# A change to a kernel

A Trainium2 kernel in raw Bass. Each change is traced through the code before it is run; then its result is given, and at the end why.

## The inputs

From the reference program:

~~~python
kernel_name = 'mk_hybrid_d2_jaxref_r8_969c8b'
~~~

The reference program's inputs, by name, type and shape:

~~~text
L0_attn_a_x: float32 [16, 256, 128]
L0_attn_a_w_aq: float32 [128, 8, 128]
L0_attn_a_w_ak: float32 [128, 8, 128]
L0_attn_a_w_av: float32 [128, 8, 128]
L0_attn_a_w_ao: float32 [8, 128, 128]
L0_attn_b_W_qkv: float32 [128, 3072]
L0_attn_b_b_qkv: float32 [3072]
L0_attn_b_W_out: float32 [1024, 128]
L0_attn_b_b_out: float32 [128]
L0_ffn_ln1_w: float32 [128]
L0_ffn_ln1_b: float32 [128]
L0_ffn_w_qkv: float32 [128, 384]
L0_ffn_w_proj: float32 [128, 128]
L0_ffn_ln2_w: float32 [128]
L0_ffn_ln2_b: float32 [128]
L0_ffn_gate_w: float32 [128, 8]
L0_ffn_gate_b: float32 [8]
L0_ffn_w1: float32 [8, 128, 512]
L0_ffn_w2: float32 [8, 512, 128]
L1_attn_a_Wq: float32 [128, 128]
L1_attn_a_bq: float32 [128]
L1_attn_a_Wk: float32 [128, 128]
L1_attn_a_bk: float32 [128]
L1_attn_a_Wv: float32 [128, 128]
L1_attn_a_bv: float32 [128]
L1_attn_a_Wo: float32 [128, 128]
L1_attn_a_bo: float32 [128]
L1_attn_a_scale: float32 [1]
L1_attn_b_ln1_g: float32 [128]
L1_attn_b_ln1_b: float32 [128]
L1_attn_b_in_proj_w: float32 [128, 512]
L1_attn_b_conv_w: float32 [256, 1, 4]
L1_attn_b_conv_b: float32 [256]
L1_attn_b_x_proj_w: float32 [256, 32]
L1_attn_b_dt_proj_w: float32 [16, 256]
L1_attn_b_dt_proj_b: float32 [256]
L1_attn_b_A_log: float32 [256, 16]
L1_attn_b_D_skip: float32 [256]
L1_attn_b_out_proj_w: float32 [256, 128]
L1_attn_b_ln2_g: float32 [128]
L1_attn_b_ln2_b: float32 [128]
L1_attn_b_q_w: float32 [128, 128]
L1_attn_b_k_w: float32 [128, 32]
L1_attn_b_v_w: float32 [128, 32]
L1_attn_b_o_w: float32 [128, 128]
L1_attn_b_ln3_g: float32 [128]
L1_attn_b_ln3_b: float32 [128]
L1_attn_b_w1: float32 [128, 512]
L1_attn_b_w2: float32 [512, 128]
L1_attn_b_w3: float32 [128, 512]
L1_ffn_Wq: float32 [128, 128]
L1_ffn_bq: float32 [128]
L1_ffn_Wk: float32 [128, 128]
L1_ffn_bk: float32 [128]
L1_ffn_Wv: float32 [128, 128]
L1_ffn_bv: float32 [128]
L1_ffn_Wo: float32 [128, 128]
L1_ffn_bo: float32 [128]
L1_ffn_ln1_g: float32 [128]
L1_ffn_ln1_b: float32 [128]
L1_ffn_ln2_g: float32 [128]
L1_ffn_ln2_b: float32 [128]
L1_ffn_gate_w: float32 [128, 8]
L1_ffn_gate_b: float32 [8]
L1_ffn_W1: float32 [8, 128, 512]
L1_ffn_b1: float32 [8, 512]
L1_ffn_W2: float32 [8, 512, 128]
L1_ffn_b2: float32 [8, 128]
~~~

## The kernel

This version passes the check below. Parts that the changes do not touch are left out, as marked.

~~~python
from contextlib import ExitStack
import concourse.bass as bass
from concourse import mybir
import numpy as np
F32 = mybir.dt.float32
BF16 = mybir.dt.bfloat16
F32R = mybir.dt.float32r
ALU = mybir.AluOpType
ACT = mybir.ActivationFunctionType
AX = mybir.AxisListType
P = 128
SEQS, L, D = 16, 256, 128
TILES = SEQS * L // P
QT = L // P
# ... lines 15 to 20 left out
    def __init__(self, sem, per=1, lead=0):
        self.sem = sem
        self.per, self.lead = per, lead
    def at(self, i, k=1):
        return i * self.per + (k + self.lead)
class Chain:
    def __init__(self, eng, own, i):
        self.eng, self.own, self.i, self.n = eng, own, i, 0
    def step(self, ins):
        ins.then_inc(self.own.sem, 1)
        self.n += 1
    def settle(self):
        self.eng.wait_ge(self.own.sem, self.own.at(self.i, self.n))
# ... lines 34 to 37 left out
def allocator(nc, ctx, prefix):
# ... lines 39 to 43 left out
    def sb(name, shape, dt=F32):
        return ctx.enter_context(nc.sbuf_tensor(prefix + name, shape, dt))
    def ps(name, shape=(P, 512), dt=F32):
        return ctx.enter_context(nc.psum_tensor(prefix + name, list(shape), dt))
    def sig(name, per=1, lead=0):
        sem = nc.alloc_semaphore(prefix + name)
        held.append(sem)
        return Signal(sem, per, lead)
# ... lines 52 to 54 left out
class Norm:
    def __init__(self, sb, sig, name, tiles=GT, per=1):
# ... lines 57 to 63 left out
    def statistics(self, dve, chain, hold, src):
# ... lines 65 to 67 left out
        dve.sem_inc(hold, 1)
# ... lines 69 to 80 left out
    def on_pool(self, pool, core, i, s=0):
# ... lines 82 to 85 left out
def await_(eng, signal, count):
    if count > 0:
        eng.wait_ge(signal.sem, count)
def small_attention(nc, core, name, *, src, norms, affine, w, q_scale, bq=None, bk=None, bv=None,
                    rope=None, causal=False, finish, out_norm=None, prefetch=None):
# ... lines 91 to 96 stand in the diff
    with ExitStack() as ctx:
        sb, ps, sig = allocator(nc, ctx, name)
        S = [ps("S0", (P, 2, 512)), ps("S1", (P, 2, 512))]
        T = [ps("T0"), ps("T1")]
# ... lines 101 to 109 stand in the diff
        turn_of, place = {}, 0
        for r in ROUNDS:
            for u in range(SLOTS):
                if u in plan and 0 <= r + ahead[plan[u]] < SEQS:
                    key = plan[u], r + ahead[plan[u]]
# ... lines 115 to 123 left out
        again = sb("again", [P, QT])
        hT = sb("hT", [P, L])
# ... lines 126 to 133 stand in the diff
        maxT = sb("maxT", [16, 2, L], F32R)
        probT = [core.AW_all[:].rearrange("p (k m j q) -> p k m j q", k=QT, m=4, j=2), sb("probT", [P, QT, 4, 2, L])[:]]
        oT = sb("oT", [P, 4, L])
        rden = sb("rden", [P, QT, H])
        on = sb("on", [P, QT, D])
# ... lines 139 to 142 left out
        ove = sb("ove", [P, QT])
        orstd = sb("orstd", [P, QT])
# ... lines 145 to 153 stand in the diff
        weighed, oT_copied = sig("weighed", 2), sig("oT_copied", 2)
# ... lines 155 to 164 stand in the diff
            return 0 <= n < SEQS
        def first_query(kt):
            return P if causal and kt else 0
        def keys(qt):
            return P if causal and qt == 0 else L
# ... lines 170 to 175 left out
        class Steps:
            def __init__(self, eng, ended):
                self.eng, self.ended, self.n = eng, ended, 0
            def step(self, ins):
                ins.then_inc(self.ended.sem, 1)
                self.n += 1
            def settle(self):
                self.eng.wait_ge(self.ended.sem, self.n)
        @block.sync
# ... lines 185 to 232 stand in the diff
                own.settle()
                await_(pool, f_made, turn_of["h", n - 1] + 1 if n else 0)
                if keeps:
                    first = [core.Y[:, n * QT + t, :] for t in range(QT)]
                else:
                    first = [yn[:, t, :] for t in range(QT)]
# ... lines 239 to 255 left out
            def advance(n):
# ... lines 257 to 261 left out
                elif finish == "y_norm":
                    await_(pool, f_made, turn_of["h", n] + 1)
# ... lines 264 to 266 left out
            def part(n):
                if rope:
                    for x in range(2):
                        pool.wait_ge(f_taken.sem, turn_of["qk"[x] * 2, n] + 1)
                        own.step(pool.tensor_tensor(out=full[:, x, :], in0=rt[:, x, 0, :], in1=rt[:, x, 1, :],
                                                    op=ALU.add))
                    own.settle()
                    if q_scale != 1.0:
                        own.step(pool.tensor_scalar(full[:, 0, :], full[:, 0, :], q_scale, None, ALU.mult))
# ... lines 276 to 282 stand in the diff
                    .then_inc(parted.sem, 1)
# ... lines 284 to 296 stand in the diff
                    .then_inc(out_rstd.sem, 1)
            for r in ROUNDS:
                if inside(r):
                    part_max(r, 1)
                if inside(r + 2):
                    part(r + 2)
                if inside(r + 2) and finish in ("X_plus", "y_norm"):
                    advance(r + 2)
                if inside(r + 1):
                    part_max(r + 1, 0)
                if inside(r + 3):
                    normalise(r + 3)
                if out_norm and inside(r - 1):
# ... lines 310 to 318 stand in the diff
                x = plan.get(u)
                if x is not None and inside(r + ahead[x]):
                    n = r + ahead[x]
                    if x == "h":
                        given(n, x)
                        await_(act, f_made, turn_of["v", n - 1] + 1 if n else 0)
# ... lines 325 to 327 left out
                        else:
                            act.activation(hT[:], F[:, 0:L], ACT.Copy).then_inc(f_taken.sem, 1)
                    elif x in ("mt0", "mt1"):
                        given(n, x)
                        jp = int(x[2])
                        await_(act, max_sent[jp], max_sent[jp].at(n, 0))
                        act.activation(maxT[:, jp, :], F[0:16, 0:L], ACT.Copy).then_inc(max_copied.sem, 1)
                        act.wait_ge(max_copied.sem, max_copied.at(n, jp + 1))
                        act.sem_inc(f_taken.sem, 1)
                    elif x == "on":
                        given(n, x)
                        await_(act, f_made, turn_of["out", n - 1] + 1 if n else 0)
                        act.activation(onT[:], F[:, 0:L], ACT.Copy).then_inc(f_taken.sem, 1)
                for jp, at in ((1, 3), (0, 13)):
                    n = r - jp
                    if u == at and inside(n):
                        act.wait_ge(weighed.sem, weighed.at(n, jp + 1))
                        await_(act, f_made, turn_of["n1", n - 1] + 1 if n else 0)
                        act.activation(oT[:, 2 * jp:2 * jp + 2, :], O[:].rearrange("p (j q) -> p j q", j=2), ACT.Copy)\
                            .then_inc(oT_copied.sem, 1)
            for r in ROUNDS:
                for u in range(SLOTS):
                    if inside(r):
                        jp, kt, m = u // 8, u // 4 % 2, u % 4
                        q0 = first_query(kt)
                        act.wait_ge(turned.sem, turned.at(r, u + 1))
                        await_(act, weighed, weighed.at(r - 1, jp + 1))
# ... lines 355 to 359 left out
        def _(dve):
            own = Steps(dve, dve_step)
            def statistics(n):
# ... lines 363 to 365 left out
                await_(dve, normed, normed.at(n - 1))
# ... lines 367 to 370 left out
            def maximum(n, a):
                jp, qt, half = a // 4, a // 2 % 2, a % 2
                dve.wait_ge(scored.sem, scored.at(n, a + 1))
                await_(dve, max_parted, max_parted.at(n - 1, jp + 1))
# ... lines 375 to 377 left out
            def after_slot(r, u):
                x = plan.get(u)
                if x is not None and inside(r + ahead[x]):
                    n = r + ahead[x]
                    if x == "qk":
                        dve.wait_ge(f_made.sem, turn_of[x, n] + 1)
                        await_(dve, parted, parted.at(n - 1))
# ... lines 385 to 388 left out
                    elif x in ("qq", "kk"):
# ... lines 390 to 392 left out
                        await_(dve, parted, parted.at(n - 1))
# ... lines 394 to 398 left out
                    elif x == "v":
                        dve.wait_ge(f_made.sem, turn_of[x, n] + 1)
                        await_(dve, weighed, weighed.at(n - 3, 2))
                        dst = Vp[:, n % 3, :, :, 0:DH]
                        got = F[:, 0:L].rearrange("p (t h d) -> p t h d", t=QT, h=H)
                        if bv is not None:
                            dve.tensor_tensor(out=dst, in0=got,
                                              in1=bv[:].rearrange("p (h d) -> p h d", h=H)[:, None]
                                              .to_broadcast([P, QT, H, DH]), op=ALU.add).then_inc(f_taken.sem, 1)
                        else:
                            dve.tensor_copy(dst, got).then_inc(f_taken.sem, 1)
                    elif x in ("n0", "n1"):
# ... lines 411 to 413 left out
                        await_(dve, f_made, turn_of["on", n - 1] + 1 if n else 0)
# ... lines 415 to 421 left out
            def finish_out(n):
# ... lines 423 to 425 left out
                if finish != "y_norm":
                    await_(dve, normed, normed.at(n))
# ... lines 428 to 441 left out
            def finish_norm(n):
                for t in range(QT):
                    own.step(dve.scalar_tensor_tensor(out=fin[:, t, :], in0=fin[:, t, :], scalar=omv[:, t, 0:1],
                                                      in1=out_norm[0], op0=ALU.subtract, op1=ALU.mult))
                own.settle()
                dve.wait_ge(out_rstd.sem, out_rstd.at(n))
                dve.wait_ge(advanced.sem, advanced.at(n))
                for t in range(QT):
                    own.step(dve.scalar_tensor_tensor(out=core.Y[:, n * QT + t, :], in0=fin[:, t, :],
                                                      scalar=orstd[:, t:t + 1], in1=core.Y[:, n * QT + t, :],
# ... lines 452 to 458 stand in the diff
            own.settle()
            for r in ROUNDS:
                for u in range(SLOTS):
                    if u % 2 == 0 and inside(r + 1):
# ... lines 463 to 469 left out
        def _(pe):
            def claim(x, n):
                await_(pe, f_taken, turn_of[x, n])
            def piece(x, n):
# ... lines 474 to 478 left out
                elif x == "qk" or x == "qq" or x == "kk":
                    pe.wait_ge(f_taken.sem, turn_of["h", n] + 1)
                    claim(x, n)
                    both = {"qk": ("q", "k"), "qq": ("q", "qr"), "kk": ("k", "kr")}[x]
# ... lines 483 to 488 left out
                elif x in ("mt0", "mt1"):
                    jp = int(x[2])
                    pe.wait_ge(max_parted.sem, max_parted.at(n, jp + 1))
# ... lines 492 to 500 left out
                elif x == "on":
                    claim(x, n)
                    for t in range(QT):
                        ins = pe.transpose(F[:, tile(t)], on[:, t, :], core.ident[:])
# ... lines 505 to 508 left out
                ins.then_inc(f_made.sem, 1)
# ... lines 510 to 516 stand in the diff
                    for b in range(2):
# ... lines 518 to 534 stand in the diff
                    pe.matmul(bank[:].rearrange("p (j q) -> p j q", j=2)[:, :, tile(kt)], core.ident16[:],
# ... lines 536 to 545 stand in the diff
                if j2 == 0:
                    await_(pe, oT_copied, oT_copied.at(n, jp))
                for kt in range(QT):
                    q0 = first_query(kt)
                    for g in range(4):
                        ins = pe.matmul(O[32 * g:32 * g + 32, j2 * L + q0:(j2 + 1) * L],
# ... lines 552 to 568 left out
def wide_attention(nc, core, name, *, heads_per_step, w, w_loaded, rope=None, bq=None, bk=None, bv=None,
                   q_scale=1.0, slopes=None, bo=None, prefetch=None):
    STEPS = 8
    AHEAD = 2
    HS = heads_per_step
    DH = P // HS
    SLOTS = 4
    US = 2 * HS
    UNITS = STEPS * US
    W0, W1 = P, 2 * P
    WIDE = W0 + W1
# ... lines 580 to 585 left out
    for w_ in range(UNITS):
# ... lines 587 to 592 left out
    with ExitStack() as ctx:
        sb, ps, sig = allocator(nc, ctx, name)
        F = [ps("F0"), ps("F1")]
        S = [ps("S0"), ps("S1")]
        T = ps("T")
# ... lines 598 to 606 left out
        biased = sb("biased", [P, 2, WIDE]) if slopes else None
# ... lines 608 to 631 left out
        turned = sig("turned", UNITS, 4)
# ... lines 633 to 638 left out
        parts = ((0, W0), (W0, WIDE))
        def bank(x, m):
# ... lines 641 to 652 left out
        def _(sp):
# ... lines 654 to 656 left out
        def _(pool):
            if rope:
                for x in "qk":
                    pool.sem_inc(ready[x].sem, ready[x].lead)
# ... lines 661 to 687 left out
        def _(act):
            for g in (taken["h"], exped, oT_copied, yT_copied) + (() if rope else (taken["k"],)) \
                    + ((taken["v"],) if bv is None else ()):
                act.sem_inc(g.sem, g.lead)
            if HS == 2:
                act.wait_ge(k_zeroed.sem, 1)
            def front_h(i, s):
                act.wait_ge(made["h"].sem, made["h"].at(i, s + 1))
                act.activation(hT[:], bank("h", 1)[:], ACT.Copy).then_inc(taken["h"].sem, 1)
            def evacuate(i, x, m):
                if x == "k" and not rope:
                    act.wait_ge(made["k"].sem, made["k"].at(i, m + 1))
                    act.wait_ge(scored.sem, scored.at(i, (m + 1 - SLOTS) * US))
                    for j in range(HS):
                        rows = slice(j * DH, (j + 1) * DH)
# ... lines 703 to 705 left out
                if x == "v" and bv is None:
                    act.wait_ge(made["v"].sem, made["v"].at(i, m + 1))
                    act.wait_ge(pv_done.sem, pv_done.at(i, (m + 1 - SLOTS) * US))
                    act.activation(V[:, m % SLOTS], bank("v", m)[:].rearrange("p (t d) -> p t d", t=GT),
                                   ACT.Copy).then_inc(taken["v"].sem, 1)
            def exponentials(i, w_):
                act.wait_ge(maxed.sem, maxed.at(i, w_ + 1))
                act.wait_ge(turned.sem, turned.at(i, w_ - 3))
                for n, (a, b) in enumerate(parts):
                    src = biased[:, w_ % 2, a:b] if slopes else S[w_ % 2][:, a:b]
# ... lines 716 to 718 left out
            def copy_out(i, w_):
                m = (w_ - LAG - 2) // US
                if (w_ - LAG - 2) % US == US - 1:
                    act.wait_ge(pv_done.sem, pv_done.at(i, (m + 1) * US))
                    act.wait_ge(projected.sem, projected.at(i, m - 1))
                    act.activation(oT[:, m % 2, :], O[m % 2][:], ACT.Copy).then_inc(oT_copied.sem, 1)
            def copy_y(i, s):
                act.wait_ge(projected.sem, projected.at(i, (s + 1) * STEPS))
                act.activation(yT[:], Z[:], ACT.Copy).then_inc(yT_copied.sem, 1)
# ... lines 728 to 746 left out
        def _(dve):
            if HS == 2:
                dve.memset(kT[:], 0.0).then_inc(k_zeroed.sem, 1)
            for g in (taken["q"], taken["out"], turn_copied) + ((taken["k"],) if rope else ()) \
                    + ((taken["v"],) if bv is not None else ()) + ((biased_up,) if slopes else ()):
                dve.sem_inc(g.sem, g.lead)
# ... lines 753 to 762 left out
            def front_apply(i, s):
# ... lines 764 to 766 left out
                dve.sem_inc(normed.sem, 1)
            def evacuate(i, x, m):
# ... lines 769 to 787 left out
                elif x == "v" and bv is not None:
                    cols = slice(m % STEPS * P, (m % STEPS + 1) * P)
                    dve.wait_ge(made["v"].sem, made["v"].at(i, m + 1))
                    dve.wait_ge(pv_done.sem, pv_done.at(i, (m + 1 - SLOTS) * US))
                    dve.tensor_tensor(out=V[:, m % SLOTS], in0=bank("v", m)[:].rearrange("p (t d) -> p t d", t=GT),
                                      in1=bv[:, None, cols].to_broadcast([P, GT, P]),
                                      op=ALU.add).then_inc(taken["v"].sem, 1)
            def maximum(i, w_):
                dve.wait_ge(scored.sem, scored.at(i, w_ + 1))
# ... lines 797 to 803 stand in the diff
                    src = biased[:, w_ % 2]
                dve.wait_ge(exped.sem, exped.at(i, w_ - 3))
                for n, (a, b) in enumerate(parts):
                    ins = dve.tensor_reduce(out=nmax[:, w_ % 4, n:n + 1], in_=src[:, a:b], op=ALU.max,
# ... lines 808 to 812 left out
            def copy_turned(i, w_):
                dve.wait_ge(turned.sem, turned.at(i, w_ + 1))
                dve.wait_ge(pv_done.sem, pv_done.at(i, w_ - 3))
                dve.tensor_copy(probT[:, w_ % 4, :], T[:, 0:WIDE]).then_inc(turn_copied.sem, 1)
            def tail(i, s):
# ... lines 818 to 828 left out
                dve.sem_inc(hold, 1)
# ... lines 830 to 854 left out
        def _(pe):
            for g in (scored, turned, pv_done, projected):
                pe.sem_inc(g.sem, g.lead)
# ... lines 858 to 872 left out
            def project(i, x, m):
                cols = slice(m % STEPS * P, (m % STEPS + 1) * P)
# ... lines 875 to 902 left out
            def turn_unit(i, w_):
# ... lines 904 to 907 left out
                ins.then_inc(turned.sem, 1)
            def weigh(i, w_):
# ... lines 910 to 915 left out
                cols = slice(j * DH, (j + 1) * DH)
# ... lines 917 to 964 left out
def experts(nc, core, name, *, affine, normed_in, w_loaded, gate, gate_b, act_fn, top, b1=None, b2=None,
            out_norm=None, prefetch=None):
    E, FC = 8, 4
    FRONT_AT = 4
    CHOSEN_AT = 3
    with ExitStack() as ctx:
        sb, ps, sig = allocator(nc, ctx, name)
# ... lines 972 to 975 left out
        def bank(s):
# ... lines 977 to 987 left out
        pick = sb("pick", [P, 2, GT, E])
# ... lines 989 to 1014 left out
        def _(sp):
# ... lines 1016 to 1018 left out
        def _(pool):
# ... lines 1020 to 1032 left out
            for e in range(E):
                pool.wait_ge(W1_rounded.sem, e + 1)
                pool.tensor_tensor(out=W1_parts[:, 1, e, :], in0=core.W1[:, e, :], in1=W1_parts[:, 0, e, :],
                                   op=ALU.subtract).then_inc(W1_split.sem, 1)
# ... lines 1037 to 1040 left out
        def _(act):
            for g in [taken[s] for s in steps if s in ("h", "comb")] + [acted]:
                act.sem_inc(g.sem, g.lead)
# ... lines 1044 to 1051 left out
            def turn(i, last):
                for e in range(E):
# ... lines 1054 to 1065 left out
                    if e == CHOSEN_AT and top == 2:
                        act.wait_ge(made["comb"].sem, made["comb"].at(i))
                        act.activation(combT[:], bank("comb")[0:E, :], ACT.Copy).then_inc(taken["comb"].sem, 1)
# ... lines 1069 to 1073 left out
        def _(dve):
            for g in [taken[s] for s in steps if s in ("logit", "bias")] + [added]:
                dve.sem_inc(g.sem, g.lead)
# ... lines 1077 to 1168 left out
        def _(pe):
# ... lines 1170 to 1226 left out
def state_space(nc, core, name, *, affine):
# ... lines 1228 to 1233 left out
    with ExitStack() as ctx:
        sb, ps, sig = allocator(nc, ctx, name)
# ... lines 1236 to 1241 left out
        def bank(u):
# ... lines 1243 to 1260 left out
        one = sb("one", [P, 1])
# ... lines 1262 to 1277 left out
        split = sig("split")
# ... lines 1279 to 1295 left out
        def _(pool):
# ... lines 1297 to 1304 left out
            for g in range(3):
                rows = sel[32 * g:32 * g + 32]
# ... lines 1307 to 1321 left out
        def _(act):
# ... lines 1323 to 1371 left out
        def _(dve):
# ... lines 1373 to 1383 left out
            def front_norm(i, s, chain, part):
# ... lines 1385 to 1388 left out
                elif part == 1:
# ... lines 1390 to 1394 left out
                    dve.sem_inc(hold, 1)
                    lns[1].statistics(dve, chain, hold, here(yn))
                else:
                    lns[1].apply(dve, chain, i, s, here(yn), here(hn))
                    chain.settle()
                    dve.sem_inc(normed.sem, 1)
            def front_tap(i, s, chain, k):
# ... lines 1402 to 1413 left out
                if k == 3:
                    dve.sem_inc(convolved.sem, 1)
            def turn(i, last):
# ... lines 1417 to 1422 left out
                dve.tensor_copy(bc[:], bank("bc")[0:32, :]).then_inc(taken["bc"].sem, 1)
# ... lines 1424 to 1428 left out
                dve.tensor_tensor(out=bc3[64:96, :], in0=left[:, 0, :], in1=left[:, 1, :], op=ALU.subtract)\
                    .then_inc(split.sem, 1)
# ... lines 1431 to 1472 left out
                dve.sem_inc(gated.sem, 1)
# ... lines 1474 to 1478 left out
            first = front_chain_of(0, 0)
# ... lines 1480 to 1485 left out
        def _(pe):
            pe.sem_inc(summed.sem, summed.lead)
# ... lines 1488 to 1510 left out
            def turn(i, last):
# ... lines 1512 to 1521 left out
                pe.wait_ge(split.sem, split.at(i))
# ... lines 1523 to 1553 left out
def gated_dense(nc, core, name, *, affine):
    FC = 4
    with ExitStack() as ctx:
        sb, ps, sig = allocator(nc, ctx, name)
# ... lines 1558 to 1580 left out
        def _(pool):
# ... lines 1582 to 1584 left out
        def _(act):
            for g in (h_taken, first_taken):
                act.sem_inc(g.sem, g.lead)
# ... lines 1588 to 1600 left out
        def _(dve):
            for g in (multiplied, out_taken):
                dve.sem_inc(g.sem, g.lead)
            def here(buf):
                return lambda t: buf[:, t, :]
            def front(i, s):
# ... lines 1607 to 1613 left out
                dve.sem_inc(normed.sem, 1)
            def turn(i, last):
# ... lines 1616 to 1629 left out
                dve.sem_inc(hold, 1)
# ... lines 1631 to 1633 left out
        def _(pe):
# ... lines 1635 to 1640 left out
            def turn(i, last):
                pe.wait_ge(h_taken.sem, h_taken.at(i))
                for f in range(FC):
                    cols = slice(f * P, (f + 1) * P)
# ... lines 1645 to 1661 left out
COLS = ("L0_ffn_ln1_w L0_ffn_ln1_b L0_ffn_ln2_w L0_ffn_ln2_b "
        "L1_attn_a_bq bq_r L1_attn_a_bk bk_r "
        "L1_attn_b_ln1_g L1_attn_b_ln1_b L1_attn_b_ln2_g L1_attn_b_ln2_b L1_attn_b_ln3_g L1_attn_b_ln3_b "
# ... lines 1665 to 1690 stand in the diff
    core.b2 = sb("b2", [8, D])
    core.bqk = sb("bqk", [P, 2, 8])
    core.W1 = sb("W1", [P, 8, 512])
    core.W2 = sb("W2", [P, 8, 4, D])
    core.AW_all = sb("AW_all", [P, 4096])
    core.AW = {x: core.AW_all[:, 1024 * n:1024 * n + 1024] for n, x in enumerate("qkvo")}
    core.in_w = sb("in_w", [P, 512])
    core.out_w = sb("out_w", [P, 2, D])
    core.x_w = sb("x_w", [P, 2, 32])
    core.dt_w = sb("dt_w", [16, 256])
    core.conv_w = sb("conv_w", [P, 2, 4])
    core.conv_b = sb("conv_b", [P, 2])
    core.dt_b = sb("dt_b", [P, 2])
    core.d_skip = sb("d_skip", [P, 2])
    core.a_log = sb("a_log", [P, 2, 16])
    core.w13 = sb("w13", [P, 2, 512])
    core.w1, core.w3 = core.w13[:, 0], core.w13[:, 1]
# ... lines 1708 to 1713 stand in the diff
    core.loaded = sig("loaded", 0)
    core.late_loaded = sig("late_loaded", 0)
    built = sig("built", 0)
    with nc.Block() as block:
        @block.sync
        def _(sp):
            sp.dma_start(core.X[:], a["x"].rearrange("(t p) d -> p t d", p=P)).then_inc(core.first_loaded.sem, 16)
            sp.dma_start(core.wide_rope, a["wide_rope"]).then_inc(core.first_loaded.sem, 16)
# ... lines 1722 to 1731 stand in the diff
                    (core.out_w[:], a["out_w"].rearrange("(c p) d -> p c d", p=P)),
                    (core.x_w[:], a["x_w"].rearrange("(c p) d -> p c d", p=P)), (core.dt_w[:], a["dt_w"]),
                    (core.conv_w[:], a["conv_w"].rearrange("(c p) k -> p c k", p=P)),
# ... lines 1735 to 1741 stand in the diff
            core.loads = n
            load_experts(sp, core, a, "l0")
            sp.wait_ge(core.first_loaded.sem, 32)
        @block.gpsimd
        def _(pool):
# ... lines 1747 to 1760 left out
def load_attention(sp, core, a, which):
    for x in "qkvo":
        sp.dma_start(core.AW[x], a[f"aw_{which}_{x}"]).then_inc(core.aw_loaded.sem, 16)
def load_wide_b(sp, core, a):
    load_attention(sp, core, a, "b")
    sp.dma_start(core.bvb, a["bvb"].rearrange("(o r) -> o r", o=1).to_broadcast([P, 1024]))\
        .then_inc(core.late_loaded.sem, 16)
    sp.wait_ge(core.late_loaded.sem, 16)
# ... lines 1769 to 1775 stand in the diff
        .then_inc(core.moe_loaded.sem, 16)
def store(nc, core, ctx, out):
    with nc.Block() as block:
        @block.sync
        def _(sp):
            base = core.loads
            sp.dma_start(out.rearrange("(t p) d -> p t d", p=P), core.X[:]).then_inc(core.loaded.sem, 16)
            sp.wait_ge(core.loaded.sem, base + 16)
def network(nc, a, out):
    core = Core()
    with ExitStack() as ctx:
        load(nc, core, ctx, a)
        def col(name):
            k = COLS.index(name)
            return core.cols[:, k:k + 1]
# ... lines 1791 to 1797 stand in the diff
                            affine=(col("L0_ffn_ln1_w"), col("L0_ffn_ln1_b")), w=sq("l", "qkvo"),
                            q_scale=8 ** -0.5, finish="y_plus", prefetch=prefetch)
# ... lines 1800 to 1802 left out
        def l0_attention_a():
            wide_attention(nc, core, "wa_", heads_per_step=1, w=aw, w_loaded=(core.aw_loaded.sem, 64),
                           rope=((wr[:, 0], wr[:, 1]), (wr[:, 2], wr[:, 3])),
                           prefetch=lambda sp: sp.wait_ge(core.loaded.sem, core.loads))
# ... lines 1807 to 1810 left out
        def l0_experts(n, prefetch=None):
            experts(nc, core, f"e0{n}_", affine=(col("L0_ffn_ln2_w"), col("L0_ffn_ln2_b")), normed_in=True,
                    w_loaded=(core.moe_loaded.sem, 32), gate=core.gates[:, 0, :], gate_b=core.gate_b[:, 0, :],
                    act_fn=ACT.Gelu_apprx_tanh, top=1, prefetch=prefetch)
        def l1_experts(n):
            experts(nc, core, f"e1{n}_", affine=None, normed_in=False, w_loaded=(core.moe_loaded.sem, 64),
                    gate=core.gates[:, 1, :], gate_b=core.gate_b[:, 1, :], act_fn=ACT.Gelu, top=2,
                    b1=core.b1, b2=core.b2, out_norm=(row("L1_ffn_ln2_g"), row("L1_ffn_ln2_b")))
        def l1_attention(n, prefetch=None):
            w = sq("a", ("q", "qr", "k", "kr", "v", "o"))
            w["bo"] = row("L1_attn_a_bo")
            small_attention(nc, core, f"l1att{n}_", src="X", norms=1, affine=None, w=w, q_scale=core.scale[:, 0:1],
                            bq=(col("L1_attn_a_bq"), col("bq_r")), bk=(col("L1_attn_a_bk"), col("bk_r")),
                            bv=row("L1_attn_a_bv"), rope=(r[:, 0], r[:, 1]), causal=True, finish="X_plus",
                            prefetch=prefetch)
# ... lines 1826 to 1840 left out
        l0_attention_a()
        l0_ffn_attention(0)
# ... lines 1843 to 1849 stand in the diff
        l1_mamba()
        grouped_attention()
# ... lines 1852 to 1854 left out
        store(nc, core, ctx, out)
def _program_inputs(inputs):
    g = {k: np.ascontiguousarray(np.asarray(v)) for k, v in inputs.items()}
    heads = np.arange(D).reshape(16, 8)
    swap = np.arange(D).reshape(-1, 2)[:, ::-1].reshape(-1)
    turn = np.concatenate([heads[:, 4:], heads[:, :4]], 1).reshape(-1)
# ... lines 1861 to 1874 stand in the diff
    qkv = g["L0_ffn_w_qkv"]
    sq = {"a_q": wq, "a_qr": wq[:, swap], "a_k": wk, "a_kr": wk[:, swap], "a_v": g["L1_attn_a_Wv"].T,
          "a_o": g["L1_attn_a_Wo"].T,
          "f_q": g["L1_ffn_Wq"], "f_k": g["L1_ffn_Wk"], "f_v": g["L1_ffn_Wv"], "f_o": g["L1_ffn_Wo"],
          "b_q": g["L1_attn_b_q_w"], "b_qr": g["L1_attn_b_q_w"][:, turn], "b_k": bk, "b_kr": bk[:, turn],
          "b_v": g["L1_attn_b_v_w"][:, kv], "b_o": g["L1_attn_b_o_w"],
# ... lines 1881 to 1887 stand in the diff
    ang = (pos[:, None] * ta).astype(np.float32)
    ia = (np.arange(D) % 8) // 2
    sign_a = np.where(np.arange(D) % 2 == 0, -1, 1).astype(np.float32)[:, None]
    tb = (np.float32(1.0) / np.float32(10000.0) ** (np.arange(0, 8, 2, dtype=np.float32) / 8)).astype(np.float32)
    angb = (pos[:, None] * tb).astype(np.float32)
    ib = np.arange(D) % 4
# ... lines 1894 to 1913 left out
    a["distance"] = np.concatenate(tiles, 1).astype(np.float32)
# ... lines 1915 to 1937 left out
~~~

## The check

Each version is built for the chip and then run in the instruction-level simulator with its race detector on. The run must end, and the outputs must be finite and agree with the reference within bounds. A version can fail by a data race, a semaphore race, a deadlock, NaN or inf, wrong values, a read of memory that it has not written, or a refusal by the build. The simulator fills memory that was never written with NaN and refuses most reads of bytes that still belong to an earlier tile.

## Change 1, to the kernel above

~~~diff
--- before.py
+++ after.py
@@ -91,6 +91,8 @@
     H, DH = 16, 8
     SLOTS = 16
     UNITS = 16
+    SENDS = 16 * 9
+    ZEROED = 6
     SRC = core.X if src == "X" else core.Y
     DST = core.X if finish == "X_plus" else core.Y
     keeps = finish in ("y_plus", "y_norm")
@@ -101,9 +103,9 @@
         O = ps("O")
         F = ps("F")
         if rope:
-            plan = {0: "h", 2: "qq", 3: "kk", 4: "mt1", 6: "v", 7: "n0", 8: "n1", 10: "on", 12: "out", 14: "mt0"}
+            plan = {0: "h", 2: "mt1", 3: "qq", 4: "kk", 6: "v", 7: "n0", 8: "n1", 9: "mt0", 11: "on", 13: "out"}
         else:
-            plan = {0: "h", 2: "qk", 4: "mt1", 6: "v", 7: "n0", 8: "n1", 10: "on", 12: "out", 14: "mt0"}
+            plan = {0: "h", 2: "mt1", 3: "qk", 5: "v", 6: "n0", 7: "n1", 9: "mt0", 10: "on", 12: "out"}
         ahead = {"h": 2, "qk": 2, "qq": 2, "kk": 2, "v": 2, "mt0": 1, "mt1": 0, "n0": -1, "n1": -1, "on": -1,
                  "out": -1}
         ROUNDS = range(-3, SEQS + 1)
@@ -126,8 +128,8 @@
         rt = sb("rt", [P, 2, 2, L]) if rope else None
         full = sb("full", [P, 2, L])
         parts = sb("parts", [P, 2, 2, L], F32R)
-        Q = sb("Q", [P, 2, 2, 3, L], F32R)
-        K = sb("K", [P, 2, 2, 8, L], F32R)
+        Q = sb("Q", [P, 2, 2, 4, L], F32R)
+        K = sb("K", [P, 2, 2, 2, 4, L], F32R)
         Vp = sb("Vp", [P, 3, QT, H, 32])
         rowmax = sb("rowmax", [P, 2, QT, 8])
         maxparts = sb("maxparts", [P, 2, QT, P], BF16)
@@ -145,9 +147,9 @@
         zeroed = sig("zeroed")
         var_ready, normed, advanced = sig("var_ready"), sig("normed"), sig("advanced")
         f_made, f_taken = sig("f_made"), sig("f_taken")
-        parted, stored = sig("parted"), sig("stored", 16)
-        sent = [sig(f"sent{hp}", 16 * 12) for hp in range(2)]
-        max_copied, max_sent = sig("max_copied", 2), [sig(f"max_sent{hp}", 16 * 3) for hp in range(2)]
+        parted, stored = sig("parted"), sig("stored", 64)
+        sent = [sig(f"sent{hp}", SENDS) for hp in range(2)]
+        max_copied, max_sent = sig("max_copied", 2), [sig(f"max_sent{hp}", 16) for hp in range(2)]
         scored, maxed = sig("scored", 8), sig("maxed", 8)
         max_parted = sig("max_parted", 2)
         turned, exped = sig("turned", UNITS), sig("exped", UNITS)
@@ -155,10 +157,6 @@
         out_var, out_rstd = sig("out_var"), sig("out_rstd")
         dve_step, pool_step = sig("dve_step"), sig("pool_step")
         block = ctx.enter_context(nc.Block())
-        def lane(e):
-            return e % 3 * 3 + e // 3
-        def lane_rows(g):
-            return 8 * (3 if g < 2 else 2)
         def tile(b):
             return slice(b * P, (b + 1) * P)
         def inside(n):
@@ -185,48 +183,52 @@
         def _(sp):
             if prefetch:
                 prefetch(sp)
+            def store(n):
+                sp.wait_ge(parted.sem, parted.at(n))
+                await_(sp, sent[1], sent[1].at(n, 0))
+                for part in range(2):
+                    for x in range(2):
+                        sp.dma_start(core.bounce[x, :, part].rearrange("r i q -> r (i q)"),
+                                     parts[:, part, x].bitcast(F32)).then_inc(stored.sem, 16)
             def send(n, hp):
                 if n < 2:
-                    sp.wait_ge(zeroed.sem, 5)
-                sp.wait_ge(stored.sem, stored.at(n, 16))
+                    sp.wait_ge(zeroed.sem, ZEROED)
                 await_(sp, turned, turned.at(n - 2, 8 * hp + 8))
-                for g in range(3):
-                    heads = lane_rows(g) // 8
-                    first = 64 * hp + 24 * g
+                sp.dma_start(Q[64:68, n % 2, hp].rearrange("p i q -> p (i q)").bitcast(F32),
+                             K[96:100, 0, 0, 0].rearrange("p i q -> p (i q)").bitcast(F32)).then_inc(sent[hp].sem, 16)
+                sp.wait_ge(stored.sem, stored.at(n, 64))
+                for lane in range(2):
+                    first = 16 * hp + 8 * lane
                     for m in range(2):
-                        rows = slice(32 * g + 16 * m, 32 * g + 16 * m + 16)
-                        src = core.bounce[2 * m, first:first + lane_rows(g)].rearrange("(d i) q -> d (i q)", d=8)
-                        sp.dma_start(Q[rows, n % 2, hp, 0:heads].rearrange("p i q -> p (i q)").bitcast(F32),
-                                     src[None].to_broadcast([2, 8, heads * L])).then_inc(sent[hp].sem, 16)
-                        src = core.bounce[1::2, first:first + lane_rows(g)].rearrange("m (d i) q -> m d (i q)", d=8)
-                        sp.dma_start(K[rows, n % 2, hp, 3 * g:3 * g + heads].rearrange("p i q -> p (i q)").bitcast(F32),
-                                     src).then_inc(sent[hp].sem, 16)
+                        rows = slice(32 * lane + 16 * m, 32 * lane + 16 * m + 16)
+                        sp.dma_start(Q[rows, n % 2, hp].rearrange("p i q -> p (i q)").bitcast(F32),
+                                     core.bounce[0, first:first + 8, m].rearrange("d i q -> d (i q)")[:, None]
+                                     .to_broadcast([8, 2, 4 * L])).then_inc(sent[hp].sem, 16)
+                        sp.dma_start(K[rows, n % 2, hp, lane].rearrange("p i q -> p (i q)").bitcast(F32),
+                                     core.bounce[1, first:first + 8].rearrange("d b i q -> (d b) (i q)"))\
+                            .then_inc(sent[hp].sem, 16)
             def send_max(n, hp):
                 sp.wait_ge(max_copied.sem, max_copied.at(n, hp + 1))
-                await_(sp, turned, turned.at(n - 2, 8 * hp + 8))
-                for i in range(3):
-                    heads = 3 if i < 2 else 2
-                    sp.dma_start(Q[96:96 + 2 * heads, n % 2, hp, i].bitcast(F32),
-                                 maxT[6 * i:6 * i + 2 * heads, hp].bitcast(F32)).then_inc(max_sent[hp].sem, 16)
+                sp.dma_start(Q[64:68, n % 2, hp].rearrange("p i q -> p (i q)").bitcast(F32),
+                             maxT[:, hp].bitcast(F32)).then_inc(max_sent[hp].sem, 16)
             for r in ROUNDS:
                 if inside(r + 1):
                     send(r + 1, 1)
                 if inside(r):
                     send_max(r, 1)
                 if inside(r + 2):
-                    n = r + 2
-                    sp.wait_ge(parted.sem, parted.at(n))
-                    await_(sp, sent[1], sent[1].at(n, 0))
-                    sp.dma_start(core.bounce.rearrange("m p q -> p m q"),
-                                 parts[:].bitcast(F32).rearrange("p m x q -> p (m x) q")).then_inc(stored.sem, 16)
-                    send(n, 0)
+                    store(r + 2)
+                    send(r + 2, 0)
                 if inside(r + 1):
                     send_max(r + 1, 0)
         @block.gpsimd
         def _(pool):
             own = Steps(pool, pool_step)
-            pool.memset(maxparts[:], 0.0).then_inc(zeroed.sem, 1)
-            pool.memset(Q[:, :, :, 2, :].bitcast(F32), 0.0).then_inc(zeroed.sem, 1)
+            own.step(pool.memset(maxparts[:], 0.0))
+            own.settle()
+            own.step(pool.memset(Q[64:128].bitcast(F32), 0.0))
+            own.settle()
+            pool.sem_inc(zeroed.sem, 1)
             def normalise(n):
                 await_(pool, var_ready, var_ready.at(n))
                 own.step(pool.tensor_tensor(out=rstd[:], in0=ve[:], in1=core.minus_half[:, 0:QT], op=ALU.pow))
@@ -276,7 +278,7 @@
                         own.settle()
                 else:
                     pool.wait_ge(f_taken.sem, turn_of["qk", n] + 1)
-                await_(pool, stored, stored.at(n - 1, 16))
+                await_(pool, stored, stored.at(n - 1, 64))
                 own.step(pool.tensor_copy(parts[:, 0], full[:]))
                 own.settle()
                 pool.tensor_tensor(out=parts[:, 1], in0=full[:], in1=parts[:, 0], op=ALU.subtract)\
@@ -284,13 +286,18 @@
             def part_max(n, jp):
                 pool.wait_ge(maxed.sem, maxed.at(n, 4 * jp + 4))
                 if n == 0 and jp == 0:
-                    pool.wait_ge(zeroed.sem, 5)
+                    pool.wait_ge(zeroed.sem, ZEROED)
                 await_(pool, f_made, turn_of[f"mt{jp}", n - 1] + 1 if n else 0)
-                both = maxparts[:, jp, :, 0:16].rearrange("p t (e m) -> p t e m", m=2)
-                own.step(pool.tensor_copy(both[:, :, :, 0], rowmax[:, jp]))
+                for t in range(QT):
+                    both = maxparts[:, jp, t, 0:16].rearrange("p (l m i) -> p l m i", l=2, m=2)
+                    one = rowmax[:, jp, t].rearrange("p (i l) -> p l i", l=2)
+                    own.step(pool.tensor_copy(both[:, :, 0], one))
                 own.settle()
-                pool.tensor_tensor(out=both[:, :, :, 1], in0=rowmax[:, jp], in1=both[:, :, :, 0], op=ALU.subtract)\
-                    .then_inc(max_parted.sem, 1)
+                for t in range(QT):
+                    both = maxparts[:, jp, t, 0:16].rearrange("p (l m i) -> p l m i", l=2, m=2)
+                    one = rowmax[:, jp, t].rearrange("p (i l) -> p l i", l=2)
+                    ins = pool.tensor_tensor(out=both[:, :, 1], in0=one, in1=both[:, :, 0], op=ALU.subtract)
+                ins.then_inc(max_parted.sem, 1)
             def out_power(n):
                 pool.wait_ge(out_var.sem, out_var.at(n))
                 pool.tensor_tensor(out=orstd[:], in0=ove[:], in1=core.minus_half[:, 0:QT], op=ALU.pow)\
@@ -310,9 +317,12 @@
                     out_power(r - 1)
         @block.scalar
         def _(act):
+            act.wait_ge(zeroed.sem, ZEROED - 4)
             for b in range(2):
-                act.activation(K[96:102, b], core.pick[96:102, None, :, None].to_broadcast([6, 2, 8, L]), ACT.Copy)\
-                    .then_inc(zeroed.sem, 1)
+                for hp in range(2):
+                    act.activation(K[64:68, b, hp].rearrange("p l i q -> p l (i q)"),
+                                   core.pick[64:68, :, None].to_broadcast([4, 2, 4 * L]), ACT.Copy)\
+                        .then_inc(zeroed.sem, 1)
             def given(n, x):
                 act.wait_ge(f_made.sem, turn_of[x, n] + 1)
             def after_slot(r, u):
@@ -452,7 +462,7 @@
                                                       op0=ALU.mult, op1=ALU.add))
                 own.settle()
             statistics(0)
-            dve.memset(K[0:96].bitcast(F32), 0.0).then_inc(zeroed.sem, 1)
+            dve.memset(K[:].bitcast(F32), 0.0).then_inc(zeroed.sem, 1)
             own.step(dve.memset(Vp[:], 0.0))
             own.settle()
             own.step(dve.memset(Vp[:, :, :, :, DH:DH + 1], 1.0))
@@ -510,7 +520,7 @@
             def score(n, a):
                 jp, qt, half = a // 4, a // 2 % 2, a % 2
                 if a % 4 == 0:
-                    pe.wait_ge(sent[jp].sem, sent[jp].at(n, 16 * 12))
+                    pe.wait_ge(sent[jp].sem, sent[jp].at(n, SENDS))
                 await_(pe, maxed, maxed.at(n, a - 1))
                 out = S[a % 2][:].rearrange("p b (j k) -> p b j k", j=2)
                 if causal:
@@ -518,17 +528,16 @@
                         pe.matmul(out[:, b, :, tile(qt)], core.ident16[:],
                                   core.causal16[:, None, :].to_broadcast([P, 2, P]),
                                   start=True, stop=False, skip_group_check=True)
-                for heads in (((0, 1), (2,), (3,)) if half == 0 else ((4, 5), (6, 7))):
-                    e, b = heads[0], heads[0] // 2 % 2
-                    ins = pe.matmul(out[:, b, e % 2:e % 2 + len(heads), 0:keys(qt)], Q[0:96, n % 2, jp, e // 3, tile(qt)],
-                                    K[0:96, n % 2, jp, lane(e):lane(e) + 3 * len(heads) - 2:3, 0:keys(qt)],
-                                    start=not causal, stop=True, skip_group_check=causal)
+                for b in range(2):
+                    ins = pe.matmul(out[:, b, :, 0:keys(qt)], Q[:, n % 2, jp, 2 * half + b, tile(qt)],
+                                    K[:, n % 2, jp, :, 2 * half + b, 0:keys(qt)], start=not causal, stop=True,
+                                    skip_group_check=causal)
                 ins.then_inc(scored.sem, 1)
             def turn(n, u):
                 jp, kt, m = u // 8, u // 4 % 2, u % 4
                 q0 = first_query(kt)
                 if u % 8 == 0:
-                    pe.wait_ge(max_sent[jp].sem, max_sent[jp].at(n, 16 * 3))
+                    pe.wait_ge(max_sent[jp].sem, max_sent[jp].at(n, 16))
                 await_(pe, exped, exped.at(n, u - 1))
                 bank = T[u % 2]
                 if causal:
@@ -536,10 +545,8 @@
                               core.causalT16[:, None, :].to_broadcast([P, 2, P]), start=True, stop=False,
                               skip_group_check=True)
                 for j2 in range(2):
-                    e = 2 * m + j2
-                    ins = pe.matmul(bank[:, j2 * L + q0:(j2 + 1) * L], K[0:102, n % 2, jp, lane(e), tile(kt)],
-                                    Q[0:102, n % 2, jp, e // 3, q0:L], start=not causal, stop=True,
-                                    skip_group_check=causal)
+                    ins = pe.matmul(bank[:, j2 * L + q0:(j2 + 1) * L], K[:, n % 2, jp, j2, m, tile(kt)],
+                                    Q[:, n % 2, jp, m, q0:L], start=not causal, stop=True, skip_group_check=causal)
                 ins.then_inc(turned.sem, 1)
             def weigh(n, jp, j2):
                 pe.wait_ge(exped.sem, exped.at(n, 8 * jp + 8))
@@ -797,7 +804,7 @@
                 src = S[w_ % 2]
                 if slopes:
                     dve.wait_ge(exped.sem, exped.at(i, w_ - 1))
-                    dve.scalar_tensor_tensor(out=biased[:, w_ % 2, :], in0=core.distance[:],
+                    dve.scalar_tensor_tensor(out=biased[:, w_ % 2, :], in0=core.distance,
                                              scalar=slopes[w_ // US * HS + w_ % HS], in1=S[w_ % 2][:, 0:WIDE],
                                              op0=ALU.mult, op1=ALU.add).then_inc(biased_up.sem, 1)
                     dve.wait_ge(biased_up.sem, biased_up.at(i, w_ + 1))
@@ -1665,26 +1672,25 @@
         "L1_ffn_bq L1_ffn_bk").split()
 ROWS = ("L1_attn_a_bv L1_attn_a_bo L1_ffn_bv L1_ffn_bo L1_ffn_ln1_g L1_ffn_ln1_b L1_ffn_ln2_g L1_ffn_ln2_b "
         "L0_attn_b_b_out").split()
-SQUARE = ("a_q a_qr a_k a_kr a_v a_o f_q f_k f_v f_o b_q b_qr b_k b_kr b_v b_o "
-          "l_q l_k l_v l_o").split()
+SQUARE = "a_q a_qr a_k a_kr a_v a_o f_q f_k f_v f_o l_q l_k l_v l_o".split()
+SQUARE_B = "b_q b_qr b_k b_kr b_v b_o".split()
 def load(nc, core, ctx, a):
     sb, ps, sig = allocator(nc, ctx, "core_")
     core.X = sb("X", [P, TILES, D])
     core.Y = sb("Y", [P, TILES, D])
-    core.bounce = nc.dram_tensor("bounce", (4, P, L), F32, kind="Internal").ap()
+    core.bounce = nc.dram_tensor("bounce", (2, 32, 2, 4, L), F32, kind="Internal").ap()
     core.ident = sb("ident", [P, P])
     core.ident16 = sb("ident16", [P, P], BF16)
     core.causal16 = sb("causal16", [P, P], BF16)
     core.causalT16 = sb("causalT16", [P, P], BF16)
-    core.pick = sb("pick", [P, 8])
+    core.pick = sb("pick", [P, 2])
     core.minus_half = sb("minus_half", [P, GT])
     core.cols = sb("cols", [P, len(COLS)])
     core.rows = sb("rows", [P, len(ROWS), D])
-    core.square = sb("square", [P, len(SQUARE), D])
+    core.square = sb("square", [P, 16, D])
     core.small_rope = sb("small_rope", [P, 4, L])
     core.scale = sb("scale", [P, 1])
     core.rank = sb("rank", [P, 8])
-    core.distance = sb("distance", [P, 3 * P])
     core.gates = sb("gates", [P, 2, 8])
     core.gate_b = sb("gate_b", [P, 2, 8])
     core.b1 = sb("b1", [P, 32])
@@ -1708,6 +1714,7 @@
     core.wide_rope = core.w13[:].rearrange("p a (b q) -> p (a b) q", b=2)
     core.bvb = core.w13[:].rearrange("p a f -> p (a f)")
     core.w2 = sb("w2", [P, 4, D])
+    core.distance = core.w2[:].rearrange("p c d -> p (c d)")[:, 0:3 * P]
     core.aw_loaded = sig("aw_loaded", 0)
     core.moe_loaded = sig("moe_loaded", 0)
     core.first_loaded = sig("first_loaded", 0)
@@ -1722,10 +1729,10 @@
             load_attention(sp, core, a, "a")
             n = 0
             for dst, src in (
-                    (core.cols[:], a["cols"]), (core.pick[:], a["pick"]), (core.square[:], a["square"]),
+                    (core.cols[:], a["cols"]), (core.pick[:], a["pick"]), (core.square[:, 0:14], a["square"]),
                     (core.rows[:], a["rows"].rearrange("(o r) d -> o r d", o=1).to_broadcast([P, len(ROWS), D])),
                     (core.small_rope[:], a["small_rope"]), (core.rank[:], a["rank"]),
-                    (core.distance[:], a["distance"]),
+                    (core.distance, a["distance"]),
                     (core.gates[:], a["gates"]), (core.b1[:], a["b1"]), (core.b2[:], a["b2"]),
                     (core.gate_b[:], a["gate_b"].rearrange("(o r) d -> o r d", o=1).to_broadcast([P, 2, 8])),
                     (core.bqk[:], a["bqk"]), (core.in_w[:], a["in_w"]),
@@ -1735,7 +1742,6 @@
                     (core.conv_b[:], a["channel"][:, 0:2]), (core.dt_b[:], a["channel"][:, 2:4]),
                     (core.d_skip[:], a["channel"][:, 4:6]),
                     (core.a_log[:], a["a_log"].rearrange("(c p) k -> p c k", p=P)),
-                    (core.w2[:], a["w2"].rearrange("(c p) d -> p c d", p=P)),
                     (core.scale[:], a["scale"].rearrange("(o n) -> o n", o=1).to_broadcast([P, 1]))):
                 sp.dma_start(dst, src).then_inc(core.loaded.sem, 16)
                 n += 16
@@ -1769,7 +1775,11 @@
 def load_dense(sp, core, a):
     sp.dma_start(core.w1, a["w1"]).then_inc(core.late_loaded.sem, 16)
     sp.dma_start(core.w3, a["w3"]).then_inc(core.late_loaded.sem, 16)
-    sp.wait_ge(core.late_loaded.sem, 48)
+    sp.dma_start(core.w2[:], a["w2"].rearrange("(c p) d -> p c d", p=P)).then_inc(core.late_loaded.sem, 16)
+    sp.wait_ge(core.late_loaded.sem, 64)
+def load_grouped(sp, core, a):
+    sp.dma_start(core.square[:, 10:16], a["square_b"]).then_inc(core.late_loaded.sem, 16)
+    sp.wait_ge(core.late_loaded.sem, 80)
 def load_experts(sp, core, a, which):
     sp.dma_start(core.W1[:], a[which + "_W1"].rearrange("e d f -> d e f")).then_inc(core.moe_loaded.sem, 16)
     sp.dma_start(core.W2[:], a[which + "_W2"].rearrange("e (c f) d -> f e c d", f=P))\
@@ -1791,7 +1801,9 @@
         def row(name):
             return core.rows[:, ROWS.index(name), :]
         def sq(prefix, parts):
-            return {x: core.square[:, SQUARE.index(prefix + "_" + x), :] for x in parts}
+            where = SQUARE_B if prefix == "b" else SQUARE
+            first = 10 if prefix == "b" else 0
+            return {x: core.square[:, first + where.index(prefix + "_" + x), :] for x in parts}
         r = core.small_rope
         def l0_ffn_attention(n, prefetch=None):
             small_attention(nc, core, f"l0att{n}_", src="X", norms=2,
@@ -1843,7 +1855,7 @@
         l0_experts(0, prefetch=lambda sp: load_wide_b(sp, core, a))
         l0_attention_b()
         l0_ffn_attention(1, prefetch=lambda sp: load_dense(sp, core, a))
-        l0_experts(1)
+        l0_experts(1, prefetch=lambda sp: load_grouped(sp, core, a))
         l1_attention(0, prefetch=lambda sp: load_experts(sp, core, a, "l1"))
         l1_ffn_attention(0)
         l1_experts(0)
@@ -1861,14 +1873,14 @@
     kv = ((np.arange(16) // 4)[:, None] * 8 + np.arange(8)).reshape(-1)
     g["bq_r"], g["bk_r"] = g["L1_attn_a_bq"][swap], g["L1_attn_a_bk"][swap]
     a = {"x": g["L0_attn_a_x"].reshape(TILES * P, D)}
-    spread = np.array([(8 * half + 3 * i + lane) * 8 + d for half in range(2) for lane in range(3) for d in range(8)
-                       for i in range(3 if lane < 2 else 2)])
+    spread = np.array([(8 * half + 2 * i + lane) * 8 + d for half in range(2) for lane in range(2) for d in range(8)
+                       for i in range(4)])
     for c in ("L1_attn_a_bq", "bq_r", "L1_attn_a_bk", "bk_r", "L1_ffn_bq", "L1_ffn_bk"):
         g[c] = g[c][spread]
     a["cols"] = np.stack([g[c] for c in COLS], 1)
-    a["pick"] = np.zeros((P, 8), np.float32)
-    for slot in range(8):
-        a["pick"][96 + slot // 3 * 2:98 + slot // 3 * 2, slot] = 1
+    a["pick"] = np.zeros((P, 2), np.float32)
+    for lane in range(2):
+        a["pick"][64 + 2 * lane:66 + 2 * lane, lane] = 1
     a["rows"] = np.stack([g[c] for c in ROWS], 0)
     wq, wk = g["L1_attn_a_Wq"].T, g["L1_attn_a_Wk"].T
     bk = g["L1_attn_b_k_w"][:, kv]
@@ -1881,7 +1893,7 @@
           "l_q": qkv[:, 0:D], "l_k": qkv[:, D:2 * D], "l_v": qkv[:, 2 * D:], "l_o": g["L0_ffn_w_proj"]}
     for x in ("a_q", "a_qr", "a_k", "a_kr", "f_q", "f_k", "b_q", "b_qr", "b_k", "b_kr", "l_q", "l_k"):
         sq[x] = sq[x][:, spread]
-    a["square"] = np.stack([sq[s] for s in SQUARE], 1)
+    a["square"], a["square_b"] = (np.stack([sq[s] for s in part], 1) for part in (SQUARE, SQUARE_B))
     a["scale"] = g["L1_attn_a_scale"]
     pos = np.arange(L, dtype=np.float32)
     ta = (np.float32(10000.0) ** (-np.arange(0, 8, 2, dtype=np.float32) / 8)).astype(np.float32)
~~~

### Trace

1. The diff, in order:
- New `SENDS` = 144 and `ZEROED` = 6. `plan` is reordered over the F bank: mt1 to slot 2, mt0 to slot 9, others shifted.
- `Q` goes from 3 to 4 slots; `K` becomes `[P,2,2,2,4,L]`.
- `stored` has step 64, `sent` 144, `max_sent` 16. `lane` and `lane_rows` go.
- sp: `store`, `send` and `send_max` are rewritten, with a zero DMA into Q[64:68].
- Pool: memsets of maxparts and Q[64:128], the `stored` wait, and `part_max` in (l m i) order.
- Act: waits `zeroed` >= 2, then writes K[64:68] four times. DVE: memset of all of K.
- PE: `score` and `turn` use all 128 rows.
- `distance` becomes a view of w2. `square` shrinks to 16, `pick` to 2, `bounce` is reshaped. w2 and the b squares load late.
- Host: `spread`, `pick`, `square_b`.

2. `zeroed`. Pool gives one `sem_inc` after `own.settle()`, DVE one, Act four: 6 = ZEROED. Act's `wait_ge(zeroed.sem, ZEROED - 4)` needs 2, and only the Pool and DVE increments exist before Act passes, so no other increment can meet it. The DVE memset follows `statistics(0)`, whose printed wait is `normed.at(-1)`, skipped by `await_`. The K memset therefore precedes Act's overwrite of K[64:68].

3. `store`. `parts[:, part, x]` is [128,256]; the destination `bounce[x, :, part]` is [32,1024]. `spread` places head 8*half+2*i+lane, element d, on partition 64*half+32*lane+4*d+i. Its row r is 16*half+8*lane+d, its slot i. Four DMAs give 64, as `stored` says. Are unequal shapes accepted? The removed Q DMA already paired [16,X] with [2,8,X]; here the inner length differs too, but both sides hold 32768 elements, and neither written AP steps partitions past dim 0.

4. `send`. For hp=1, lane=1, `first` = 24 and rows are 96+...? No: rows are 32*lane+16*m, so 32:48 and 48:64. Correctly, Q gets part m of d repeated twice in rows 2d, 2d+1; K gets parts 0 and 1 in those rows. Summed over both m, all four part products appear. DMAs number 1+2*2*2 = 9, or 144. All Q rows 0:64 are written. K of lane 0 has data only in rows 0:32 and lane 1 only in 32:64, with zeros elsewhere from the DVE memset.

5. Does the zero DMA race? It reads K[96:100,0,0,0], cleared before `zeroed` 6 and never rewritten by the printed code: Act writes 64:68, the DMAs 0:64. It writes Q[64:68] after `await_(sp, turned, turned.at(n - 2, 8 * hp + 8))`, the last reader of the old maxima. `score` waits for all 144. `send_max` runs after `max_copied`, which follows F's mt piece, `max_parted`, `maxed` and so every score of that jp. Its dropped `turned` wait is carried by that chain. Pool's Q memset precedes through `zeroed`.

6. Maxima. maxparts column 8*l+4*m+i becomes maxT row 8*l+4*m+i. The [16,256] source flattened into [4,1024] puts it at partition 64+2*l+m, slot i. `pick` sets 64,65 for lane 0 and 66,67 for lane 1. rowmax (i l) is e = 2i+l, as `score` writes bank b, lane j with i = 2*half+b. `turn` uses e = 2m+j2, as before.

7. Pool `part_max`. Both copies are stepped and settled before the subtracts. Only the second subtract increments. Could the first be unfinished on some Q7 core? The Trainium skill's GPSIMD page says a core starts instruction N+1 after its share of N and that completion needs all eight cores, so the second's increment covers the first. The two write different t and neither reads the other.

8. Bounce reuse. `store(r+2)` waits for `sent[1].at(n, 0)`, but `send(r+1, 0)` also read bounce. What covers it? `parted(r+2)` follows `f_taken` of qk or kk in round r. Those pieces now stand at slots 3 or 4, later than slot 2. `maximum` for r+1 is paced at even u, so score a=0 with its `sent[0]` wait belongs to the start of that round. The PE loop itself is left out; the move only makes qk later. The same chain keeps the next `sent[0]` increments behind PE's wait.

9. Deadlock in round r. PE mt1 at slot 2 needs `part_max(r, 1)`, first in Pool's round, whose maxima ended at slot 14 of round r-1. turn 8 needs `send_max(r, 1)`, which precedes `store` on sp. `store(r+2)` needs qk at slots 3 or 4; `send(r+2, 0)` needs turned 8, through slot 7. mt0 at slot 9 needs `part_max(r+1, 0)`: a=3, slot 6. Pool's `part(r+2)` before it needs slot 4. `send_max(r+1, 0)` then serves turn 0 of round r+1. Score a=4 at about slot 8 needs `send(r+1, 1)`, issued first on sp. In round -2 only `store(0)` and `send(0, 0)` apply; in round 16 turns have stopped and mt1 is not inside.

10. Other plan users. DVE "v" at slot 5 waits `weighed.at(r-1, 2)`, which Act already needs at u=3. n0 at slot 6 follows the oT copy at u=3. "on" and "out" keep their order after n1; `turn_of` is computed from `plan`, and every F user claims its turn. The call slot of `finish_out` is left out.

11. `max_sent` is now one DMA per n: 16. Act waits `max_sent[jp].at(n, 0)` before rewriting maxT. The order mt0(n), mt1(n), mt0(n+1) keeps `max_copied` counts 1, 2.

12. PE shapes. Moving K is [128,2,256] = 512 columns, into one bank of S. Rows 68:128 of both operands are zero, and Q[64:68] is zero during scores, so no NaN enters. Act's K write starts at partition 64 with [4,2,1024] on both sides. `turn` reads 128 keys by up to 256 queries.

13. w2/distance. The distance view takes 384 of 512 floats. Its reader is wide attention b, and `load_dense` rewrites w2 in the following block. `late_loaded` runs 16, then 64 with three more DMAs, then 80. w1 and w3 load in that same prefetch, so the dense reader comes later. `n` drops with the removed load, and `core.loads` follows.

14. square. SQUARE has 6+4+4 = 14 entries, l at 10..13. `load_grouped` overwrites 10:16 during `l0_experts(1)`, after the last l0 ffn attention; six b names fill 10..15. `sq` adds 10 for b. `small_rope` is built in omitted lines, which must keep following `spread`.

15. Space. Q grows by 4096; distance saves 1536, square 2048, pick 24: net +488 bytes at the small attention. The printed core tensors come to about 111750 bytes. The printed rope-case tensors (Q 16384, K 32768, Vp 12288, probT 16384, rt, parts and oT 4096 each, and the rest) come to about 97550. That is 209300 of the about 208 KiB usable in the Trainium skill's SBUF page. Some 2 KiB of named but undeclared buffers (yn, onT) bring it to about 211350. It is close, the exact total cannot be formed, and nothing printed exceeds the limit.

16. Weighing. No printed line leads to a fault; the residual risks are space and omitted lines. The riskiest new access is the zeroing DMA on Q[64:68], closed by `await_(sp, turned, ...)` before it and `pe.wait_ge(sent[jp].sem, sent[jp].at(n, SENDS))` after. The forecast is a pass.

Verdict before the run: it passes the check (chance of passing: 77 in 100).

### Result

The version passed the check. It also gave the right result on a Trainium2 chip.

## Why change 1 passed

A near version failed with a data race:

~~~text
RaceCondition: Serialization hazard (Pool instruction with Q7 core 4 writing SBUF partitions 64-79 then Pool instruction with Q7 core 0 writing SBUF partitions 64-79): the earlier instruction is Pool instruction #407 and engine Pool is only synchronized with Pool instructions through #406 when the current instruction issues; two Q7 cores both reading, or both writing, the same 16 SBUF partitions at the same time can corrupt data and hang the Pool engine (seen on trn2 hardware). Make the Pool engine wait for the earlier instruction's completion before it issues the current one.
Earlier instruction:
[cut]
~~~

From that version to this one:

~~~diff
--- before.py
+++ after.py
@@ -93,5 +93,5 @@
     UNITS = 16
     SENDS = 16 * 9
-    ZEROED = 7
+    ZEROED = 6
     SRC = core.X if src == "X" else core.Y
     DST = core.X if finish == "X_plus" else core.Y
@@ -219,13 +219,15 @@
                 if inside(r + 2):
                     store(r + 2)
+                    send(r + 2, 0)
                 if inside(r + 1):
                     send_max(r + 1, 0)
-                if inside(r + 2):
-                    send(r + 2, 0)
         @block.gpsimd
         def _(pool):
             own = Steps(pool, pool_step)
-            pool.memset(maxparts[:], 0.0).then_inc(zeroed.sem, 1)
-            pool.memset(Q[64:128].bitcast(F32), 0.0).then_inc(zeroed.sem, 1)
+            own.step(pool.memset(maxparts[:], 0.0))
+            own.settle()
+            own.step(pool.memset(Q[64:128].bitcast(F32), 0.0))
+            own.settle()
+            pool.sem_inc(zeroed.sem, 1)
             def normalise(n):
                 await_(pool, var_ready, var_ready.at(n))
~~~

The place most easily broken is the pair of Pool memsets. The old kernel cleared `maxparts[:]` and `Q[:, :, :, 2, :]`, both from partition 0, so each Q7 core kept the same partitions. The change clears `Q[64:128]`. Cores are counted from the operand's start partition, so core 0 now writes 64-79, which core 4 writes in the `maxparts` memset. Program order on Pool does not order different cores.

The line that keeps it right is the first `own.settle()`, after `own.step(pool.memset(maxparts[:], 0.0))`: Pool waits for that memset before issuing the Q one. The second `own.settle()` does the same before later Pool work that starts at partition 0 again, and it makes `pool.sem_inc(zeroed.sem, 1)` a signal for both memsets. With one Pool, one DVE and four Act increments, `ZEROED = 6` is the matching count.

The near version had both memsets back to back, each with `.then_inc(zeroed.sem, 1)` and no wait on Pool. Its message, core 4 then core 0, both writing 64-79, fits exactly this pair; likely #407 is the `maxparts` memset, since the message names no operand. The rule comes from the message; the GPSIMD page's warning that consecutive Pool instructions are no barrier between cores supports it. The moved `send` is not what the message names.

The trace in hindsight. No step examined the deciding hazard. Step 2 quotes `own.settle()` only to count `zeroed` to 6, and step 7 checks cores only in `part_max`. Step 16's "riskiest new access", the zeroing DMA, is a sound closure of another risk.

Step 4 is false where it says "K of lane 0 has data only in rows 0:32 and lane 1 only in 32:64": Act also puts ones in rows 64, 65 for lane 0 and 66, 67 for lane 1, as step 6 itself states.

Steps 8, 13, 14 and 15 rest partly on left-out lines. The pass settles that the tensors fit, that the unequal DMA shapes are accepted, and that the bounce reuse and slot order hold in the simulator. The chip run shows a right result there, not that every order is safe.

To carry over. When a change moves a Pool operand's start partition, recount which Q7 core touches which 16 partitions in the Pool instructions just before and after it, and look for a Pool wait on completion wherever different cores meet on the same ones.
